# A change to a kernel

A Trainium2 kernel in raw Bass. Each change is traced through the code before it is run; then its result is given, and at the end why.

## The inputs

From the reference program:

~~~python
kernel_name = 'mk_conv_attn_hybrid_d4_conv_nchw256_r4_8990c9'
~~~

The reference program's inputs, by name, type and shape:

~~~text
x: float32 [32, 64, 16, 16]
L0_conv_dw0_w: float32 [64, 1, 3, 3]
L0_conv_dw0_s: float32 [64]
L0_conv_dw0_b: float32 [64]
L0_conv_f0_w1: float32 [128, 64, 1, 1]
L0_conv_f0_s1: float32 [128]
L0_conv_f0_b1: float32 [128]
L0_conv_f0_w2: float32 [64, 128, 1, 1]
L0_conv_f0_s2: float32 [64]
L0_conv_f0_b2: float32 [64]
L0_conv_wq: float32 [64, 64]
L0_conv_wkv: float32 [128, 64]
L0_conv_pos: float32 [1, 49, 64]
L0_conv_scale_p: float32 [1, 1, 64]
L0_conv_dwc_w: float32 [16, 1, 5, 5]
L0_conv_dwc_b: float32 [16]
L0_conv_proj_w: float32 [64, 64]
L0_conv_proj_b: float32 [64]
L0_conv_dw1_w: float32 [64, 1, 3, 3]
L0_conv_dw1_s: float32 [64]
L0_conv_dw1_b: float32 [64]
L0_conv_f1_w1: float32 [128, 64, 1, 1]
L0_conv_f1_s1: float32 [128]
L0_conv_f1_b1: float32 [128]
L0_conv_f1_w2: float32 [64, 128, 1, 1]
L0_conv_f1_s2: float32 [64]
L0_conv_f1_b2: float32 [64]
L1_conv_fc1_w: float32 [16, 64]
L1_conv_ln_g: float32 [16]
L1_conv_ln_b: float32 [16]
L1_conv_fc2_w: float32 [64, 16]
L1_conv_x_weight: float32 [1]
L2_attn_W_x: float32 [128, 64]
L2_attn_b_x: float32 [128]
L2_attn_W_slice: float32 [16, 16]
L2_attn_b_slice: float32 [16]
L2_attn_W_temp: float32 [1, 16]
L2_attn_b_temp: float32 [1]
L2_attn_W_out: float32 [64, 128]
L2_attn_b_out: float32 [64]
L2_ffn_U_i: float32 [64, 64]
L2_ffn_V_i: float32 [64, 64]
L2_ffn_b_i: float32 [64]
L2_ffn_U_f: float32 [64, 64]
L2_ffn_V_f: float32 [64, 64]
L2_ffn_b_f: float32 [64]
L2_ffn_U_c: float32 [64, 64]
L2_ffn_V_c: float32 [64, 64]
L2_ffn_b_c: float32 [64]
L2_ffn_U_o: float32 [64, 64]
L2_ffn_V_o: float32 [64, 64]
L2_ffn_b_o: float32 [64]
L3_attn_q_weight: float32 [64, 64]
L3_ffn_gate_w: float32 [64, 16]
L3_ffn_gate_b: float32 [16]
L3_ffn_w1: float32 [16, 64, 128]
L3_ffn_w2: float32 [16, 64, 128]
L3_ffn_w3: float32 [16, 128, 64]
~~~

## The kernel

This version passes the check below. Parts that the changes do not touch are left out, as marked.

~~~python
from contextlib import ExitStack
import numpy as np
import concourse.bass as bass
from concourse import mybir
ALU = mybir.AluOpType
ACT = mybir.ActivationFunctionType
AXX = mybir.AxisListType.X
F32 = mybir.dt.float32
F16 = mybir.dt.float16
BF16 = mybir.dt.bfloat16
P = 128
C = 64
B = 32
HB = B // 2
# ... lines 15 to 17 left out
TW = 512
# ... lines 19 to 28 left out
LAYOUT = {
# ... lines 30 to 33 left out
    "rest": dict(dw1_w=9, dw1_s=1, dw1_b=1, f1_w1=256, f1_s1=1, f1_b1=1, f1_w2=64, f1_s2=1, f1_b2=1,
                 center=128, mean=128, var_rows=4 * 8, spread=4 * 128, pair=128, fold=128, group16=128, fc1=32, ln_g=32, ln_b=32, fc2=128,
                 x_weight=1, eps5=1, lstm_half=1, w_x=256, b_x=1, w_slice=128, b_slice=1,
                 temp_rows=2 * 2 * HEADS, temp_spread=256, b_temp=1,
                 w_out=256, b_out=1, u_i=128, u_g=128, u_o=128, v_i=128, v_g=128, v_o=128,
                 lstm_b=128, gate_sel=384, q_w=128, gate_w=32, gate_b=32, idx_w=32),
}
def widths(chunk):
    return sum(LAYOUT[chunk].values())
# ... lines 43 to 55 left out
def tile_of(ap, t):
    return ap[:, bass.ds(t * TW, TW)]
def padded(ap, t, dy, dx):
    off = (1 + dy) * PADW + 1 + dx
    v = ap[:, bass.ds(t * (2 * PADI) + off, 2 * PADI)]
    return v.rearrange("p (a r c) -> p a r c", a=2, r=PADW)[:, :, 0:SIDE, 0:SIDE]
def conv_ffn_stage(nc, m, layer, out, stats=None):
# ... lines 63 to 68 left out
    with ExitStack() as c:
        def sb(name, shape, dt=F32):
            return c.enter_context(nc.sbuf_tensor(f"L{layer}_{name}", shape, dt))
# ... lines 72 to 92 left out
        def rows_of(t, q):
            off = (q // 3) * PADW + q % 3
            v = m.xpad[:, bass.ds(t * (2 * PADI) + off, 2 * PADI)].rearrange("p (r c) -> p r c", c=PADW)
# ... lines 96 to 98 left out
        if layer == 0:
            @block.sync
            def _(sp):
                xd = m.x.rearrange("(h g b) c n -> g h c b n", h=2, b=4)
                for g in range(4):
                    if g == 0:
                        sp.dma_start(m.chunk["conv0"][:], m.dram["conv0"]).then_inc(m.conv0_landed, 16)
# ... lines 106 to 108 left out
                for name, s in (("attn", m.attn_landed), ("rest", m.rest_landed)):
                    sp.dma_start(m.chunk[name][:], m.dram[name]).then_inc(s, 16)
# ... lines 111 to 161 left out
        def _(act):
            def first_tap(i):
                for k in range(2):
# ... lines 165 to 168 left out
                    act.activation(acc_rows(k), rows_of(t, 0), ACT.Identity, bias=dw_b[:, 0:1],
                                   scale=taps[:, 0:1]).then_inc(acc_ready, 1)
            def hidden(i):
                for k in range(2):
                    t = 2 * i + k
                    act.wait_ge(down_done, t + 1)
                    for h in range(2):
                        act.wait_ge(up_done, 2 * t + h + 1)
                        act.activation(hid[:, k, h, :], m.bank[2 + 2 * k + h][:], ACT.Relu, bias=b1[:, 0:1],
                                       scale=s1[:, 0:1]).then_inc(hid_ready, 1)
            def ffn_out(i):
                for k in range(2):
# ... lines 181 to 183 left out
                    act.activation(branch[:, k, :], m.bank[6 + k][:], ACT.Identity, bias=b2[:, 0:1],
# ... lines 185 to 200 left out
        def _(dve):
# ... lines 202 to 218 left out
            def finish(i):
# ... lines 220 to 224 left out
                for k in range(2):
                    t = 2 * i + k
                    if stats is not None:
                        dve.wait_ge(out_ready, t + 3)
                        for a in range(2):
                            o = out[:, bass.ds(t * TW + a * HW, HW)]
                            dve.bn_stats(stats[:, bass.ds(t * 2 + a, 1), :], o).then_inc(stat_ready, 1)
# ... lines 232 to 250 left out
def attention_stage(nc, m, x2):
# ... lines 252 to 260 left out
    with ExitStack() as c:
        def sb(name, shape, dt=F32):
            return c.enter_context(nc.sbuf_tensor(f"att_{name}", shape, dt))
# ... lines 264 to 268 left out
        bias = sb("bias", [P, 1])
# ... lines 270 to 289 left out
        bank = m.bank
# ... lines 291 to 339 left out
        def _(pe):
            def qkv(G):
# ... lines 342 to 345 left out
                pe.matmul(bank[0][:], p["ident"], pos[:, 0 if G < FULL else 1].unsqueeze(1).broadcast_to([P, GU, P]),
                          start=True, stop=False, skip_group_check=True)
                for j in range(GU):
                    x, o = xw[:, GU * (G % 4) + j, :], slice(j * P, (j + 1) * P)
                    pe.matmul(bank[0][:, o], x, wk[:], start=False, stop=True, skip_group_check=True)
# ... lines 351 to 390 left out
            def kv_mixed(G, j):
# ... lines 392 to 398 left out
                for a in range(2):
                    r = slice(SLOT * a, SLOT * (a + 1))
                    for h in range(2):
                        out = bank[2 + a][C * h:C * (h + 1), 0:MW]
                        pe.matmul(out, kn[r, G % 2, j * P + C * h:j * P + C * (h + 1)],
                                  valm[r, j, h].rearrange("p w n -> p (w n)"), start=True, stop=False,
                                  skip_group_check=True)
                        mm = pe.matmul(out.rearrange("p (w n) -> p w n", w=W)[:, :, C:HC],
                                       pad[r, 4, C * h:C * (h + 1)],
                                       p["padind"][r, :].rearrange("p (w n) -> p w n", w=W), start=False, stop=True,
                                       skip_group_check=True)
# ... lines 410 to 422 left out
            def attend_mixed(G, j):
# ... lines 424 to 429 left out
                for w in range(W):
                    for h in range(2):
                        for a in range(2):
                            r = slice(C * h, C * (h + 1))
                            mm = pe.matmul(bank[6 + h][SLOT * a:SLOT * (a + 1), j * HC:(j + 1) * HC],
                                           qtm[r, n % 2, a, w * SLOT:(w + 1) * SLOT], kvmm[r, n % 2, a, w, :],
                                           start=(w == 0), stop=(w == W - 1), skip_group_check=True)
# ... lines 437 to 488 left out
        def _(act):
# ... lines 490 to 494 left out
            act.activation(sc[:, 2, :], sc[:, 1, :], ACT.Ln, bias=1.0).then_inc(s["act_setup"], 1)
            act.activation(sc[:, 3, :], p["scale"], ACT.Relu).then_inc(s["act_setup"], 1)
            act.wait_ge(s["pe_setup"], 1)
            act.activation(bias[:], bank[7][:, 0:1], ACT.Identity, bias=p["proj_b"][:, 0:1])\
# ... lines 499 to 548 left out
            def finish_run(r):
# ... lines 550 to 559 left out
                for j in range(n):
                    act.wait_ge(s["proj_done"], done + j + 1)
                    act.activation(proj[:, GU * j * P:GU * (j + 1) * P], bank[YT_BANK[j]][:], ACT.Identity,
                                   bias=bias[:, 0:1]).then_inc(s["proj_ready"], 1)
# ... lines 564 to 593 left out
            def link(ins):
                count[0] += 1
                ins.then_inc(s["setup"], 1)
                dve.wait_ge(s["setup"], count[0])
# ... lines 598 to 731 left out
def whiten_stage(nc, m):
    p = m.par
    with ExitStack() as c:
        def sb(name, shape, dt=F32):
            return c.enter_context(nc.sbuf_tensor(f"wh_{name}", shape, dt))
# ... lines 737 to 751 left out
        half = sb("half", [P, C])
# ... lines 753 to 764 left out
        bank = m.bank
        @block.tensor
        def _(pe):
# ... lines 768 to 781 left out
            pe.matmul(bank[7][:, 0:P], zero[:], zero[:], start=True, stop=False, skip_group_check=True)
            with pe.Fori(0, TILES // 2) as i:
# ... lines 784 to 790 left out
                for k in range(2):
                    t = 2 * i + k
                    pe.wait_ge(s["xt_ready"], t + 3)
                    for q in range(4):
                        o = xt[:, k, q * P:(q + 1) * P]
                        mm = pe.matmul(bank[7][:, 0:P], o, o, start=False, stop=False, skip_group_check=True)
                    mm.then_inc(s["tile_gram"], 1)
            pe.matmul(bank[7][:, 0:P], zero[:], zero[:], start=False, stop=True, skip_group_check=True)\
# ... lines 799 to 811 left out
            with pe.Fori(0, TILES // 4) as i:
                for k in range(4):
# ... lines 814 to 816 left out
                    pe.matmul(bank[k + 1][:], wP[:], tile_of(m.xn, t), start=True, stop=True)\
                      .then_inc(s["app_done"], 1)
        @block.scalar
        def _(act):
# ... lines 821 to 827 left out
            act.activation(scal[:, 1:2], p["x_weight"], ACT.Sigmoid).then_inc(s["sig_ready"], 1)
            act.wait_ge(s["fc2_done"], 1)
            act.activation(gate[:], bank[4][:, 0:HB], ACT.Sigmoid).then_inc(s["sig_ready"], 1)
# ... lines 831 to 836 left out
            with act.Fori(0, HB // 4) as i:
                for k in range(4):
                    n = 4 * i + k
                    act.activation(m.xn[:, bass.ds(n * HW, HW)], m.xa[:, bass.ds(n * HW, HW)], ACT.Identity,
                                   scale=a[:, bass.ds(n, 1)], bias=b[:, bass.ds(n, 1)]).then_inc(s["x_ready"], 1)
            act.wait_ge(s["gate_ready"], 1)
            with act.Fori(0, TILES // 4) as i:
                for k in range(4):
                    t = 4 * i + k
                    act.wait_ge(s["out_ready"], t + 1)
                    for q in range(2):
                        n = 2 * t + q
                        act.activation(rest[:, k, q * HW:(q + 1) * HW], m.xa[:, bass.ds(n * HW, HW)], ACT.Identity,
                                       scale=ga[:, bass.ds(n, 1)], bias=gb[:, bass.ds(n, 1)])\
                           .then_inc(s["rest_ready"], 1)
        @block.vector
        def _(dve):
            count = [0]
            def link(ins):
                count[0] += 1
                ins.then_inc(s["dve_step"], 1)
                dve.wait_ge(s["dve_step"], count[0])
# ... lines 859 to 886 left out
            def two(v):
# ... lines 888 to 892 left out
            link(dve.tensor_reduce(hs[:, 0, :], two(h[:, 0, :]), AXX, ALU.add))
            link(dve.tensor_scalar(hs[:, 0, :], hs[:, 0, :], 1.0 / HD, None, ALU.mult))
            link(dve.tensor_tensor(two(h[:, 1, :]), two(h[:, 0, :]), over16(hs[:, 0, :]), ALU.subtract))
            link(dve.tensor_tensor(h[:, 2, :], h[:, 1, :], h[:, 1, :], ALU.mult))
            link(dve.tensor_reduce(hs[:, 1, :], two(h[:, 2, :]), AXX, ALU.add))
# ... lines 898 to 900 left out
            link(dve.tensor_tensor(two(h[:, 3, :]), two(h[:, 1, :]), over16(hs[:, 3, :]), ALU.mult))
# ... lines 902 to 907 left out
            with dve.Fori(0, TILES // 2) as i:
                for k in range(2):
                    t = 2 * i + k
                    dve.wait_ge(s["xt_done"], t + 1)
                    for q in range(2):
                        n = 2 * t + q
                        dve.tensor_scalar(xc[:, k, q * HW:(q + 1) * HW], m.xa[:, bass.ds(n * HW, HW)],
                                          a[:, bass.ds(n, 1)], bc[:, bass.ds(n, 1)], ALU.mult, ALU.add)\
# ... lines 916 to 929 left out
            link(dve.tensor_tensor(half[:], pw[:, 3, 0:C], pw[:, 3, C:P], ALU.add))
            link(dve.tensor_tensor(sigma[:].rearrange("p (h n) -> p h n", h=2),
                                   half[:].unsqueeze(1).broadcast_to([P, 2, C]),
# ... lines 933 to 960 left out
def layer_norm_stage(nc, m, prefix, out_tile):
    p = m.par
    R = 8
    with ExitStack() as c:
# ... lines 965 to 967 left out
        s = {n: sem(n) for n in ("warm", "zeroed", "centred", "sq_ready", "copied", "var_done", "std_ready",
                                 "inv_ready", "spread_done", "xn_ready")}
        block = c.enter_context(nc.Block())
        bank = m.bank
# ... lines 972 to 996 left out
        def _(act):
            act.activation(sq[:, 0, 0:1], p["ident"][:, 0:1], ACT.Sqrt).then_inc(s["warm"], 1)
            act.wait_ge(s["warm"], 1)
            for i in range(GROUPS):
# ... lines 1001 to 1008 left out
                act.activation(std[0:R, i, :], bank[4 + i][0:R, :], ACT.Sqrt, bias=m.eps5[0:R, 0:1])\
# ... lines 1010 to 1026 left out
def slice_attention_stage(nc, m):
    p = m.par
    LOG_NEG_LOG_EPS = float(np.log(-np.log(np.float32(1e-6)), dtype=np.float32))
    with ExitStack() as c:
        def sb(name, shape, dt=F32):
            return c.enter_context(nc.sbuf_tensor(f"sl_{name}", shape, dt))
# ... lines 1033 to 1049 left out
        bank = m.bank
        R = 2 * HEADS
        XP, XT, TM, LG, ET, GT, OB = bank[0], bank[1], bank[2], bank[3:5], bank[5], bank[6], bank[7]
        def run(engine, step):
            step(-2, 0, True, False, False, False)
            step(-1, 1, True, True, False, False)
            step(0, 0, True, True, True, False)
            with engine.Fori(0, TILES // 2 - 2) as i:
                for k in range(1, 3):
                    step(2 * i + k, k % 2, True, True, True, True)
            step(TILES - 3, 1, True, True, True, True)
            step(TILES - 2, 0, False, True, True, True)
            step(TILES - 1, 1, False, False, True, True)
            step(TILES, 0, False, False, False, True)
        @block.tensor
        def _(pe):
            def step(t, k, ahead, first, second, third):
                u = t + 1
                def project(h):
                    pe.wait_ge(s["xps_ready"], 2 * (t + 2) + h + 1)
                    pe.matmul(XP[:], p["w_x"][:, h * P:(h + 1) * P], tile_of(m.xn, t + 2),
# ... lines 1071 to 1143 left out
            run(pe, step)
        @block.scalar
        def _(act):
# ... lines 1147 to 1150 left out
            def step(t, k, ahead, first, second, third):
# ... lines 1152 to 1156 left out
                def exponentials(h):
                    act.wait_ge(s["negmax_ready"], 2 * t + h + 1)
                    act.wait_ge(s["o_done"], t + 1)
                    for b in range(2):
                        act.activation(ex[:, k, h, b * HW:(b + 1) * HW], logit[:, h, b * HW:(b + 1) * HW],
                                       ACT.Exp, bias=negmax[:, h, b:b + 1],
# ... lines 1163 to 1168 left out
                for h in range(2):
                    if ahead:
# ... lines 1171 to 1173 left out
                        act.activation(xps[:, h, :], XP[:], ACT.Identity, bias=p["b_x"][:, 0:1])\
# ... lines 1175 to 1179 left out
            run(act, step)
        @block.vector
        def _(dve):
# ... lines 1183 to 1188 left out
            def step(t, k, ahead, first, second, third):
# ... lines 1190 to 1217 left out
                    dve.wait_ge(s["max_ready"], n + 1)
                    dve.tensor_scalar(negmax[:, h, :], negmax[:, h, :], -1.0, None, ALU.mult)\
                       .then_inc(s["negmax_ready"], 1)
                def normaliser(j):
                    if j:
                        dve.wait_ge(s["f_step"], 6 * t + j)
                    else:
                        dve.wait_ge(s["ex_ready"], 4 * t + 8)
                    if j == 0:
                        ins = dve.reciprocal(f[:, 0, :], tot[:, k, :])
                    elif j == 1:
                        ins = dve.tensor_tensor(f[:, 1, :], tot[:, k, :], f[:, 0, :], ALU.mult)
                    elif j == 2:
                        ins = dve.tensor_scalar(f[:, 1, :], f[:, 1, :], 1e-5, None, ALU.add)
                    elif j == 3:
                        ins = dve.reciprocal(f[:, 2, :], f[:, 1, :])
                    elif j == 4:
                        ins = dve.tensor_tensor(f[:, 2, :], f[:, 2, :], f[:, 0, :], ALU.mult)
                    else:
                        ins = dve.tensor_tensor(f[:, 3, :], f[:, 2, :], f[:, 0, :], ALU.mult)
                    ins.then_inc(s["f_step"], 1)
                if first:
                    tokens(0)
                    inverse_temperatures()
                if third:
                    dve.wait_ge(s["o_done"], t + 2)
                    xa = tile_of(m.xa, t - 1)
                    dve.scalar_tensor_tensor(xa, OB[:], p["b_out"][:, 0:1], xa, ALU.add, ALU.add)\
                       .then_inc(s["out_ready"], 1)
                if second:
                    normaliser(0)
                if first:
                    tokens(1)
                if second:
                    normaliser(1)
                    dve.wait_ge(s["gt_done"], t + 3)
                    dve.wait_ge(s["bm_ready"], t + 1)
                    dve.tensor_tensor(gtm[:], GT[:].rearrange("p (n g) -> p n g", n=4),
                                      p["group16"].unsqueeze(1).broadcast_to([P, 4, P]), ALU.mult)\
                       .then_inc(s["gtm_ready"], 1)
                    normaliser(2)
                if first:
                    scaled(0)
                if second:
                    normaliser(3)
                if first:
                    largest(0)
                if second:
                    normaliser(4)
                if first:
                    scaled(1)
                if second:
                    normaliser(5)
                if first:
                    largest(1)
                if second:
                    dve.wait_ge(s["b_done"], t + 1)
                    dve.wait_ge(s["f_step"], 6 * t + 6)
                    dve.wait_ge(s["o_done"], t + 2)
                    dve.tensor_tensor(bm[:], OB[:].rearrange("p (n g) -> p n g", n=4),
                                      f[:, 3, :].unsqueeze(2).broadcast_to([P, 4, P]), ALU.mult)\
                       .then_inc(s["bm_ready"], 1)
            run(dve, step)
        @block.gpsimd
        def _(pool):
            pool.sem_inc(s["lt_done"], 2)
            pool.sem_inc(s["gt_done"], 2)
            pool.sem_inc(s["o_done"], 2)
def lstm_stage(nc, m):
    p = m.par
    STEPS = 8
    CH = STEPS * HB
    SC = 2.0 ** 12
    with ExitStack() as c:
        def sb(name, shape, dt=F32):
            return c.enter_context(nc.sbuf_tensor(f"ls_{name}", shape, dt))
        xn = m.xn_steps
        hs = sb("hs", [P, 2 * STEPS, HB])
        hx, unscale = sb("hx", [P, 2, STEPS, HB]), sb("unscale", [P, STEPS, HB])
        u = sb("u", [P, 3, P])
# ... lines 1298 to 1314 stand in the diff
            def o_of(b, step):
                return (bank[b][:, 2 * step * HB:2 * (step + 1) * HB].rearrange("p (g b) -> p g b", g=2),
                        bank[2 + b][:, step * HB:(step + 1) * HB])
            def prepare(chunk, b, part):
                two = bank[b][:, 0:2 * CH].rearrange("p (s g b) -> p s g b", s=STEPS, g=2)
                sel = p["gate_sel"][0:3, :].rearrange("p (s g b) -> p s g b", s=STEPS, g=3)
                x = xn[:, bass.ds(chunk * CH, CH)]
                if part == 0:
                    pe.matmul(two, bias[0:3, :], sel[:, :, 0:2, :], start=True, stop=False, skip_group_check=True)
                elif part < 3:
                    pe.matmul(two[:, :, part - 1, :], u[:, part - 1, :], x, start=False, stop=False,
                              skip_group_check=True)
                elif part == 3:
                    pe.matmul(bank[2 + b][:, 0:CH], bias[0:3, :], sel[:, :, 2, :], start=True, stop=False,
                              skip_group_check=True)
                else:
                    pe.matmul(bank[2 + b][:, 0:CH], u[:, 2, :], x, start=False, stop=False, skip_group_check=True)
            pe.wait_ge(s["u_ready"], 1)
            pe.wait_ge(s["zeros"], 1)
            for part in range(5):
                prepare(0, 0, part)
            with pe.Fori(0, HW // (2 * STEPS)) as i:
                for b in range(2):
                    for q in range(STEPS):
                        t = 2 * STEPS * i + STEPS * b + q
                        pe.wait_ge(s["h1_ready"], t + 1)
                        ig, o = o_of(b, q)
                        for part in range(3):
                            for g in range(3):
                                pe.matmul(ig[:, g, :] if g < 2 else o, vp[part][:, g, :], h1[:],
                                          start=False, stop=False, skip_group_check=True)
                        pe.wait_ge(s["h2_ready"], t + 1)
                        for g in range(3):
# ... lines 1348 to 1355 stand in the diff
        def _(act):
            act.activation(tc[:, 0:1], p["ident"][:, 0:1], ACT.Tanh).then_inc(s["warm"], 1)
            with act.Fori(0, HW // (2 * STEPS)) as i:
# ... lines 1359 to 1372 stand in the diff
            pool.memset(unscale[:], 1.0 / SC).then_inc(s["split_step"], 1)
            pool.wait_ge(s["split_step"], 1)
            with pool.Fori(0, HW // (2 * STEPS)) as i:
                for b in range(2):
                    j = 2 * i + b
                    pool.wait_ge(s["h32_ready"], STEPS * (j + 1))
                    pool.tensor_tensor(hx[:, b], hs[:, STEPS * b:STEPS * (b + 1), :], unscale[:], ALU.mult)\
                        .then_inc(s["scaled"], 1)
                    pool.wait_ge(s["scaled"], j + 3)
                    x = xa_bt[:, :, bass.ds(STEPS * j, STEPS)]
                    pool.tensor_tensor(x, hx[:, b].rearrange("p s b -> p b s"), x, ALU.add).then_inc(s["out_ready"], 1)
        @block.vector
        def _(dve):
            count = [0]
            def link(ins):
# ... lines 1388 to 1405 stand in the diff
            dve.sem_inc(s["zeros"], 1)
            dve.sem_inc(s["h1_ready"], 1)
            dve.sem_inc(s["h2_ready"], 1)
            dve.sem_inc(s["hc_ready"], 1)
            with dve.Fori(0, HW // (2 * STEPS)) as i:
                for b in range(2):
# ... lines 1412 to 1426 stand in the diff
                        h32 = hs[:, STEPS * b + q, :]
                        dve.tensor_tensor(h1[:], og[:], tc[:], ALU.mult).then_inc(s["h1_ready"], 1)
# ... lines 1429 to 1435 stand in the diff
    with ExitStack() as c:
        def sb(name, shape, dt=F32):
            return c.enter_context(nc.sbuf_tensor(f"sg_{name}", shape, dt))
        sem = c.enter_context(StageSemaphores(nc, "sg"))
        x = sb("x", [P, 2, TW])
        qz = sb("qz", [P, 2, 2, TW])
        xt = sb("xt", [P, 2, TW])
        att = sb("att", [P, 4, TW])
        names = "zeroed warm x_ready q_done q_ready xt_done xt_ready s_done att_ready v_done out_ready".split()
        s = {n: sem(n) for n in names}
        block = c.enter_context(nc.Block())
        bank = m.bank
        SB = (6, 7, 3, 2)
        def run(engine, step):
            step(-1, 1, True, False)
            with engine.Fori(0, TILES // 2 - 1) as i:
                for k in range(2):
                    step(2 * i + k, k, True, True)
            step(TILES - 2, 0, True, True)
            step(TILES - 1, 1, False, True)
        @block.gpsimd
        def _(pool):
            pool.sem_inc(s["v_done"], 8)
            with pool.Fori(0, TILES // 2) as i:
                for k in range(2):
                    t = 2 * i + k
                    pool.wait_ge(s["v_done"], 4 * t + 4)
                    pool.tensor_copy(x[:, k, :], tile_of(m.xn, t)).then_inc(s["x_ready"], 1)
        @block.tensor
        def _(pe):
            def step(t, k, prepare, attend):
                u = t + 1
                def scores(n):
                    h, b = n // 2, n % 2
                    pe.wait_ge(s["att_ready"], 4 * t + n + 1)
                    for q in range(2):
                        mm = pe.matmul(bank[SB[n]][:, q * HW:(q + 1) * HW],
                                       x[:, k, (2 * b + q) * P:(2 * b + q + 1) * P],
                                       qz[:, k, h, b * HW:(b + 1) * HW], start=True, stop=True)
                    mm.then_inc(s["s_done"], 1)
                def values(n):
                    h, b = n // 2, n % 2
                    pe.wait_ge(s["att_ready"], 4 * t + n + 5)
                    for q in range(2):
                        mm = pe.matmul(bank[k][C * h:C * (h + 1), b * HW:(b + 1) * HW],
                                       xt[:, k, (2 * b + q) * P + C * h:(2 * b + q) * P + C * (h + 1)],
                                       att[:, n, q * HW:(q + 1) * HW], start=(q == 0), stop=(q == 1))
                    mm.then_inc(s["v_done"], 1)
                if attend:
                    pe.wait_ge(s["q_ready"], 2 * t + 3)
                    scores(0)
                    scores(1)
                if prepare:
                    pe.wait_ge(s["x_ready"], u + 1)
                    pe.wait_ge(s["q_ready"], 2 * u + 1)
                    pe.matmul(bank[4][:], p["q_w"], x[:, 1 - k, :], start=True, stop=True).then_inc(s["q_done"], 1)
                if attend:
                    scores(2)
                    scores(3)
                if prepare:
                    pe.wait_ge(s["xt_ready"], u + 1)
                    for q in range(4):
                        mm = pe.transpose(bank[5][:, q * P:(q + 1) * P], x[:, 1 - k, q * P:(q + 1) * P], p["ident"])
                    mm.then_inc(s["xt_done"], 1)
                if attend:
                    pe.wait_ge(s["xt_ready"], t + 2)
                    pe.wait_ge(s["out_ready"], t + 1)
                    for n in range(4):
                        values(n)
            run(pe, step)
        @block.scalar
        def _(act):
            act.sem_inc(s["q_ready"], 1)
            act.sem_inc(s["att_ready"], 4)
            act.activation(att[:, 0, 0:1], p["ident"][:, 0:1], ACT.Sigmoid).then_inc(s["warm"], 1)
            act.wait_ge(s["warm"], 1)
            act.wait_ge(s["zeroed"], 1)
            def step(t, k, prepare, attend):
                u = t + 1
                def weights(n):
                    act.wait_ge(s["s_done"], 4 * t + n + 1)
                    act.wait_ge(s["v_done"], 4 * t + n + 1 + 4)
                    act.activation(att[:, n, :], bank[SB[n]][:], ACT.Sigmoid).then_inc(s["att_ready"], 1)
# ... lines 1519 to 1530 left out
            run(act, step)
        @block.vector
        def _(dve):
# ... lines 1534 to 1536 left out
            def step(t, k, prepare, attend):
# ... lines 1538 to 1546 left out
            run(dve, step)
def route_stage(nc, m):
    p = m.par
    G = TILES * 4 * 2
    with ExitStack() as c:
        def sb(name, shape, dt=F32):
            return c.enter_context(nc.sbuf_tensor(f"ro_{name}", shape, dt))
# ... lines 1554 to 1559 left out
        names = "warm gate_done lg_ready exp_in e_ready step d_ready dt_done "\
# ... lines 1561 to 1563 left out
        bank = m.bank
        @block.tensor
        def _(pe):
            for t in range(TILES):
                if t >= 2:
                    pe.wait_ge(s["lg_ready"], t - 1)
                for q in range(4):
                    mm = pe.matmul(bank[4 + t % 2][:, q * 2 * E:(q + 1) * 2 * E],
                                   m.xn[:, t * TW + q * P:t * TW + (q + 1) * P], p["gate_w"], start=True, stop=True)
# ... lines 1573 to 1583 left out
        def _(act):
            act.activation(top[:, 3, 0:1], p["ident"][:, 0:1], ACT.Exp).then_inc(s["warm"], 1)
            act.wait_ge(s["warm"], 1)
# ... lines 1587 to 1599 left out
        def _(dve):
# ... lines 1601 to 1607 left out
            def link(ins):
                count[0] += 1
                ins.then_inc(s["step"], 1)
                dve.wait_ge(s["step"], count[0])
# ... lines 1612 to 1635 left out
def expert_stage(nc, m):
# ... lines 1637 to 1640 left out
    with ExitStack() as c:
        def sb(name, shape, dt=F32):
            return c.enter_context(nc.sbuf_tensor(f"ex_{name}", shape, dt))
# ... lines 1644 to 1646 left out
        part, acc = sb("part", [P, 2, 2, TW]), sb("acc", [P, 2, TW])
        s = {n: sem(n) for n in ("warm", "up1_done", "up2_done", "gated_ready", "hid_ready", "down_done",
# ... lines 1649 to 1681 left out
        def _(pool):
            for t in range(TILES):
                if t >= 2:
                    pool.wait_ge(stored[t % 2], 32 * (t // 2))
                for e in range(E):
# ... lines 1687 to 1689 left out
                    pool.tensor_tensor(acc[:, t % 2, :], part[:, (e // 2) % 2, e % 2, :],
# ... lines 1691 to 1693 left out
        def _(pe):
            def up(G, j):
# ... lines 1696 to 1700 left out
                elif j < 4:
# ... lines 1702 to 1705 left out
                for h in range(2):
                    r = slice(C * h, C * (h + 1))
                    mm = pe.matmul(pair_of_up(G, j)[:, h * TW:(h + 1) * TW],
                                   m.w12[r, (2 * e + w) * HID:(2 * e + w + 1) * HID],
                                   m.xn[r, t * TW:(t + 1) * TW], start=True, stop=True)
# ... lines 1711 to 1730 left out
        def _(act):
            act.activation(gated[:, 0, 0:1], p["ident"][:, 0:1], ACT.Silu).then_inc(s["warm"], 1)
            act.wait_ge(s["warm"], 1)
# ... lines 1734 to 1740 left out
        def _(dve):
# ... lines 1742 to 1748 left out
            def weigh(G, r):
# ... lines 1750 to 1755 left out
                dve.tensor_tensor(part[:, r], pair_of_down(G, r)[:].rearrange("p (e n) -> p e n", e=2),
# ... lines 1757 to 1766 left out
def param_views(m):
    views = {}
    for chunk, cols in LAYOUT.items():
        at = 0
        for name, n in cols.items():
            views[name] = m.chunk[chunk][:, at:at + n]
            at += n
    return views
def build(nc, x, dram, out):
    m = Mem()
    m.x, m.dram, m.out = x, dram, out
    with ExitStack() as c:
        m.chunk = {n: c.enter_context(nc.sbuf_tensor(f"par_{n}", [P, widths(n)], F32)) for n in LAYOUT}
# ... lines 1780 to 1784 left out
        m.bank = [m.wide[k // 2][:, k % 2 * TW:(k % 2 + 1) * TW] for k in range(8)]
# ... lines 1786 to 1795 left out
        m.xn = m.xpad[:, 0:COLS]
        whiten_stage(nc, m)
        def normed(t):
            return tile_of(m.xn, t).rearrange("p (b t) -> p b t", b=2)
        layer_norm_stage(nc, m, "ln2", normed)
        slice_attention_stage(nc, m)
        CH = 8 * HB
        with nc.sbuf_tensor("xn_steps", [P, COLS + CH], F32) as xn_steps:
# ... lines 1804 to 1814 left out
def both(w, cols=None):
    o = np.zeros((2 * w.shape[0], 2 * w.shape[1]), w.dtype)
# ... lines 1817 to 1823 left out
def by_half(w):
    o = np.zeros((P, 2 * w.shape[1]), w.dtype)
# ... lines 1826 to 1828 left out
def out_by_half(w):
    o = np.zeros((w.shape[0], 2 * P), w.dtype)
# ... lines 1831 to 1833 left out
def padded_rows(a, n=P):
    o = np.zeros((n, a.shape[1]), a.dtype)
    o[:a.shape[0]] = a
    return o
def lay_out(v):
# ... lines 1839 to 1854 left out
    pos = np.zeros((P, P), f)
# ... lines 1856 to 1865 left out
    pos_m, wind, padind = np.zeros((P, P), f), np.zeros((P, 5), f), np.ones((WR * WR, 5), f)
# ... lines 1867 to 1874 left out
    def convolution(tokens):
        toep = np.zeros((P, HD, P), f)
        for _, _, n, to, ro, co in tokens:
            for _, _, k, at, ri, ci in tokens:
                if k == n and abs(ri - ro) <= 2 and abs(ci - co) <= 2:
                    for a in range(2):
                        toep[SLOT * a + at, :, SLOT * a + to] = w[:, ri - ro + 2, ci - co + 2]
# ... lines 1882 to 1894 left out
    half = (i[:, None] // C == np.arange(8)[None, :] % 2)
    tile = np.arange(8)[None, :] // 2
    q["var_rows"] = np.concatenate([(half & (tile == k)) / f(C) for k in range(4)], 1).astype(f)
    q["spread"] = np.concatenate([padded_rows((half & (tile == k)).T.astype(f)) for k in range(4)], 1)
# ... lines 1899 to 1917 left out
    lstm_b = np.zeros((3, P), f)
    for n, g in enumerate(("i", "c", "o")):
        q["u_" + "igo"[n]] = both(v[f"L2_ffn_U_{g}"])
        q["v_" + "igo"[n]] = both(v[f"L2_ffn_V_{g}"])
        lstm_b[n] = np.tile(v[f"L2_ffn_b_{g}"], 2)
    q["lstm_b"] = padded_rows(lstm_b)
    q["lstm_half"] = padded_rows(np.array([[0.5], [1.0], [0.5]], f))
# ... lines 1925 to 1931 left out
    for chunk, cols in LAYOUT.items():
        for name, n in cols.items():
            assert q[name].shape == (P, n), (name, q[name].shape)
        arrays[chunk] = np.concatenate([q[name] for name in cols], 1)
# ... lines 1936 to 1939 left out
def heads8(w):
    o = np.zeros((P, P), w.dtype)
# ... lines 1942 to 1957 left out
~~~

## The check

Each version is built for the chip and then run in the instruction-level simulator with its race detector on. The run must end, and the outputs must be finite and agree with the reference within bounds. A version can fail by a data race, a semaphore race, a deadlock, NaN or inf, wrong values, a read of memory that it has not written, or a refusal by the build. The simulator fills memory that was never written with NaN and refuses most reads of bytes that still belong to an earlier tile. The race detector takes semaphore waits and drains, with what follows from them, as order. Queue order serves between TensorE's matmuls and transposes, except in the row-tile case below; on another engine it does not order a compute instruction's write after an earlier compute instruction's read, whatever the distance. It also counts as data races, when nothing orders them, two engines on one PSUM bank and 32-partition quadrant, reads included; two matmuls from different row tiles of one tiling mode into one bank and quadrant; and two Pool instructions in which different Q7 cores both read or both write the same 16 partitions, the cores being counted from each operand's start partition. A wait on an engine's compute instruction covers its earlier compute instructions. Most reads of SBUF or PSUM bytes last written under another tensor's name are refused, padding included.

## Change 1, to the kernel above

~~~diff
--- before.py
+++ after.py
@@ -1298,17 +1298,18 @@
         bias = sb("bias", [P, P])
         vs, rest = sb("vs", [P, 3, P]), sb("rest", [P, 3, P])
         vp = [sb(f"v{k}", [P, 3, P], BF16) for k in range(3)]
-        gates, ig, cell, hc, tc = (sb("gates", [P, 3, HB]), sb("ig", [P, HB]), sb("cell", [P, HB]),
-                                   sb("hc", [P, HB]), sb("tc", [P, HB]))
+        terms, cells = sb("terms", [P, 2, HB, 2]), sb("cells", [P, HB, 2])
+        to, tc = sb("to", [P, HB]), sb("tc", [P, HB])
         og = sb("og", [P, HB])
         h1, h2 = sb("h1", [P, HB], F16), sb("h2", [P, HB], F16)
-        names = ("split_step w_step u_ready zeros warm z_done zo_done o_ready "
-                 "gates_ready ig_ready cell_ready tc_ready og_ready h1_ready h32_ready h2_ready hc_ready "
+        names = ("split_step w_step u_ready zeros warm zi_done zg_done zo_done o_ready "
+                 "gates_ready cell_ready tc_ready og_ready h1_ready h32_ready h2_ready hc_ready "
                  "scaled out_ready").split()
         sem = c.enter_context(StageSemaphores(nc, "ls"))
         s = {n: sem(n) for n in names}
         block = c.enter_context(nc.Block())
         bank = m.bank
+        cell, hc = cells[:, :, 1], terms[:, 1, :, 1]
         xa_bt = m.xa[:].rearrange("p (b t) -> p b t", b=HB)
         @block.tensor
         def _(pe):
@@ -1348,8 +1349,7 @@
                             for part in range(2):
                                 mm = pe.matmul(ig[:, g, :] if g < 2 else o, vp[part][:, g, :], h2[:],
                                                start=False, stop=(part == 1), skip_group_check=True)
-                            if g:
-                                mm.then_inc(s["z_done"] if g == 1 else s["zo_done"], 1)
+                            mm.then_inc((s["zi_done"], s["zg_done"], s["zo_done"])[g], 1)
                         if q < 5:
                             prepare(2 * i + b + 1, 1 - b, q)
         @block.scalar
@@ -1359,14 +1359,17 @@
                 for b in range(2):
                     for q in range(STEPS):
                         t = 2 * STEPS * i + STEPS * b + q
-                        act.wait_ge(s["z_done"], t + 1)
-                        act.activation(gates[:, 0:2, :], bank[b][:, 2 * q * HB:2 * (q + 1) * HB].rearrange(
-                            "p (g b) -> p g b", g=2), ACT.Tanh).then_inc(s["gates_ready"], 1)
+                        act.wait_ge(s["zi_done"], t + 1)
+                        act.activation(terms[:, 1, :, 0], bank[b][:, 2 * q * HB:(2 * q + 1) * HB], ACT.Sigmoid)\
+                           .then_inc(s["gates_ready"], 1)
+                        act.wait_ge(s["zg_done"], t + 1)
+                        act.activation(terms[:, 0, :, 1], bank[b][:, (2 * q + 1) * HB:(2 * q + 2) * HB], ACT.Tanh)\
+                           .then_inc(s["gates_ready"], 1)
                         act.wait_ge(s["zo_done"], t + 1)
-                        act.activation(gates[:, 2, :], bank[2 + b][:, q * HB:(q + 1) * HB], ACT.Tanh)\
+                        act.activation(to[:], bank[2 + b][:, q * HB:(q + 1) * HB], ACT.Sigmoid)\
                            .then_inc(s["o_ready"], 1)
                         act.wait_ge(s["cell_ready"], t + 1)
-                        act.activation(tc[:], cell[:], ACT.Tanh).then_inc(s["tc_ready"], 1)
+                        act.activation(tc[:], cell, ACT.Tanh).then_inc(s["tc_ready"], 1)
         @block.gpsimd
         def _(pool):
             pool.sem_inc(s["scaled"], 2)
@@ -1388,18 +1391,18 @@
                 count[0] += 1
                 ins.then_inc(s["w_step"], 1)
                 dve.wait_ge(s["w_step"], count[0])
+            dve.memset(terms[:], 0.0)
+            dve.memset(cells[:], 0.0)
             for g, n in enumerate("igo"):
-                half = 1.0 if n == "g" else 0.5
-                dve.tensor_scalar(u[:, g, :], p[f"u_{n}"], half, None, ALU.mult)
-                dve.tensor_scalar(vs[:, g, :], p[f"v_{n}"], half / SC, None, ALU.mult)
-            link(dve.tensor_scalar(bias[0:3, :], p["lstm_b"][0:3, :], p["lstm_half"][0:3, :], None, ALU.mult))
+                dve.tensor_copy(u[:, g, :], p[f"u_{n}"])
+                dve.tensor_scalar(vs[:, g, :], p[f"v_{n}"], 1.0 / SC, None, ALU.mult)
+            link(dve.tensor_copy(bias[0:3, :], p["lstm_b"][0:3, :]))
             link(dve.tensor_copy(vp[0][:], vs[:]))
             link(dve.tensor_tensor(rest[:], vs[:], vp[0][:], ALU.subtract))
             link(dve.tensor_copy(vp[1][:], rest[:]))
             link(dve.tensor_tensor(vs[:], rest[:], vp[1][:], ALU.subtract))
             dve.tensor_copy(vp[2][:], vs[:])
             dve.memset(xn[:, COLS:COLS + CH], 0.0)
-            dve.memset(hc[:], 0.0)
             dve.memset(h1[:], 0.0)
             link(dve.memset(h2[:], 0.0))
             dve.sem_inc(s["u_ready"], 1)
@@ -1412,15 +1415,14 @@
                     dve.wait_ge(s["scaled"], 2 * i + b + 1)
                     for q in range(STEPS):
                         t = 2 * STEPS * i + STEPS * b + q
-                        dve.wait_ge(s["gates_ready"], t + 1)
-                        dve.scalar_tensor_tensor(ig[:], gates[:, 0, :], 1.0, gates[:, 1, :], ALU.add, ALU.mult)\
-                           .then_inc(s["ig_ready"], 1)
-                        dve.wait_ge(s["ig_ready"], t + 1)
+                        dve.wait_ge(s["gates_ready"], 2 * t + 2)
                         dve.wait_ge(s["hc_ready"], t + 1)
-                        dve.scalar_tensor_tensor(cell[:], ig[:], 0.5, hc[:], ALU.mult, ALU.add)\
+                        dve.tensor_tensor_scan(cells[:].rearrange("p b k -> p (b k)"),
+                                               terms[:, 0].rearrange("p b k -> p (b k)"),
+                                               terms[:, 1].rearrange("p b k -> p (b k)"), 0.0, ALU.mult, ALU.add)\
                            .then_inc(s["cell_ready"], 1)
                         dve.wait_ge(s["o_ready"], t + 1)
-                        dve.tensor_scalar(og[:], gates[:, 2, :], SC / 2, SC / 2, ALU.mult, ALU.add)\
+                        dve.tensor_scalar(og[:], to[:], SC, None, ALU.mult)\
                            .then_inc(s["og_ready"], 1)
                         dve.wait_ge(s["tc_ready"], t + 1)
                         dve.wait_ge(s["og_ready"], t + 1)
@@ -1429,7 +1431,7 @@
                         dve.tensor_tensor(h32, og[:], tc[:], ALU.mult).then_inc(s["h32_ready"], 1)
                         dve.wait_ge(s["h32_ready"], t + 1)
                         dve.tensor_tensor(h2[:], h32, h1[:], ALU.subtract).then_inc(s["h2_ready"], 1)
-                        dve.scalar_tensor_tensor(hc[:], h32, 1.0 / SC, cell[:], ALU.mult, ALU.mult)\
+                        dve.scalar_tensor_tensor(hc, h32, 1.0 / SC, cell, ALU.mult, ALU.mult)\
                            .then_inc(s["hc_ready"], 1)
 def sigmoid_attention_stage(nc, m):
     p = m.par
~~~

### Trace

1. Inventory of the diff, in order.
- Allocation: `gates` [P,3,HB] and `ig` go. `terms` [P,2,HB,2], `cells` [P,HB,2] and `to` [P,HB] arrive. `cell` and `hc` become views `cells[:, :, 1]` and `terms[:, 1, :, 1]`.
- Semaphores: `z_done` and `ig_ready` go; `zi_done` and `zg_done` arrive.
- PE: each gate group now increments its own semaphore, including g = 0.
- ACT: one Tanh over two gates in `bank[b]` becomes a Sigmoid over the i columns after `zi_done` and a Tanh over the g columns after `zg_done`. The o gate becomes a Sigmoid into `to`.
- DVE setup: memsets of `terms` and `cells`; the halvings of `u`, `vs` and `bias` go; the memset of `hc` goes.
- DVE loop: two instructions become one `tensor_tensor_scan`; `og` is `to * SC`; `hc` is written through the view.

2. Space and names. `terms` is 2*16*2*4 = 256 bytes per partition, `cells` 128, `to` 64: 448 in all. Removed are `gates` 192 and `ig`, `cell`, `hc` at 64 each: 384. `tc` stays. Growth is 64 bytes. The semaphore list loses two names and gains two, so the count stays at 19.

3. Arithmetic of the scan. The flattened order is b, then k. For k = 0, data0 is `terms[:,0,:,0]`, zero from the memset and never rewritten, and data1 is the sigmoid of i. The state becomes 0*previous + i = i. For k = 1, data0 is tanh(g) and data1 is `hc`, giving g*i + hc. That lands in `cells[:, :, 1]`, which is `cell`. The old form was 0.5*(tanh(zi/2)+1)*tanh(zg) + hc, the same value, because sigmoid(z) = 0.5*(tanh(z/2)+1). The weights and bias lose their halves to match. `og` was SC/2*(tanh+1) and is now SC*sigmoid. The values agree on this reading.

4. First writes. `terms` and `cells` are set by DVE before the first `link`, whose wait covers them. The first ACT write to `terms` follows `zi_done`, which PE raises only after `pe.wait_ge(s["u_ready"], 1)`, and DVE raises `u_ready` after the links. The first scan reads `hc` as zero from that memset. Every byte is written under its own name before it is read.

5. Counts of the new waits. `gates_ready` gains 2 per step and DVE waits for 2t+2: 2 at t = 0, 4 at t = 1, 2*HW at the last step t = HW-1. Both increments come from ACT. `hc_ready` starts at 1 by `sem_inc` and step t needs t+1, so at t = 5 the five earlier `hc` writes are complete. `zi_done`, `zg_done` and `zo_done` each gain 1 per step against waits of t+1.

6. Reuse of the SBUF buffers. Does the ACT write to `terms[:, 1, :, 0]` at t+1 meet the scan's read at t? PE at t+1 waits for `h1_ready`, and `h1` at t follows `tc_ready`, which follows `cell_ready` from the scan, so it is ordered. The `hc` write into `terms` sits behind `tc_ready`, hence behind the scan. The next scan overwrites `cells` only after `hc_ready`, which covers the `hc` instruction's read, and after `tc_ready` for ACT's read. `to` is rewritten after `h1_ready`, which follows the `og_ready` wait. All close.

7. PSUM placement. `o_of(b, q)` puts i and g in `bank[b][:, 2*step*HB:2*(step+1)*HB]`, and o in `bank[2 + b]`. With HB = 16 and q = 0, i occupies columns 0..15 of `bank[b]` and g columns 16..31. `m.bank` slices are TW = 512 fp32 columns, one 2 KiB bank each. So i and g share one bank, on all 128 partitions and hence all four quadrants.

8. Is anything between ACT's read of i and PE's writes of g? After `pe.wait_ge(s["h2_ready"], t + 1)` PE runs, for t = 0, b = 0: g = 0, parts 0 and 1 into `bank[0]` columns 0..15, the last one raising `zi_done` to 1; then at once g = 1, parts 0 and 1 into `bank[0]` columns 16..31, raising `zg_done`; then g = 2 into `bank[2]`. The group loop has no wait between g = 0 and g = 1.
ACT meanwhile passes `act.wait_ge(s["zi_done"], t + 1)` at 1 and reads `bank[b][:, 2 * q * HB:(2 * q + 1) * HB]`, which is `bank[0]` columns 0..15. It does not wait for `zg_done` until its next instruction. Thus ACT's read of `bank[0]` and PE's g = 1 writes into `bank[0]` have no order either way.

9. Do disjoint columns save it? The Trainium skill's page on PSUM says a PE write and a ScalarE read on the same bank and quadrant collide even at disjoint columns, with a `PSUM_COLLISION` error and damaged data. The check counts two engines on one bank and quadrant as a data race. The removed code raised `z_done` only at g == 1, when PE had moved on to `bank[2 + b]`; that protection went with it.

10. Is the conflict confined to one step? At q = 3 of b = 1 the same pair occurs in `bank[1]`, columns 96..111 against 112..127, and again at the last t. The second ACT read, after `zg_done`, meets only PE's g = 2 writes in `bank[2 + b]` and `prepare` into bank `1 - b` and its partner, so it is clean. The o read in `bank[2 + b]` follows `zo_done`; `prepare` parts 3 and 4 then write `bank[2 + (1 - b)]`, another bank.

11. Operand legality. The scan takes SBUF inputs starting at partition 0, so their quadrants match; ACT writes fp32 at a stride of two elements; `hc` and `cell` are plain views. No printed line shows a refusal.

12. Weighing. Values, counts and SBUF ordering hold. The one fault is step 8: unordered PE writes and an ACT read in the same bank and quadrants on every time step, independent of schedule. The forecast is a data race in the form of a PSUM bank conflict.

Verdict before the run: it fails with a data race (chance of passing: 4 in 100).

### Result

The version failed with a data race.

~~~text
PsumBankConflict: PSUM bank conflict (core 0): Activation READ(wide0) and the earlier PE WRITE(wide0) both use PSUM bank 0, partitions 0-31, and nothing orders them: the earlier instruction is PE instruction #1343 and engine Activation is only synchronized with PE instructions through #1341.
Prior Instruction I-5052 :  PE Matmult out=[dt.float32@wide0_set+16:[[1024, 128], [1, 16]]] in=[dt.float16@ls_h2_set:[[16, 128], [1, 16]], dt.bfloat16@ls_v1_set+128:[[384, 128], [1, 128]]] start_tensor_calc=False stop_tensor_calc=True tile_size=(128, 128) tile_position=(0, 0)  update:S[ls_zg_done]++1
Current Instruction I-5383 : ACT Activation wait:S[ls_zi_done]>=R[Activation_tmp_5380] out=[dt.float32@ls_terms_set+32:[[64, 128], [2, 16]]] in=[dt.float32@wide0_set:[[1024, 128], [1, 16]], 0, 1, 0] func=ActivationFunctionType.Sigmoid  update:S[ls_gates_ready]++1
~~~

## Trying a fix

Step 8 found this fault. PE #1343 writes `wide0` from column 16 and raises `ls_zg_done`; Activation reads from column 0 after `ls_zi_done`, ordered only through #1341. The repair must put `zg_done` before the Sigmoid; PE's next group is in `bank[2 + b]`.

~~~diff
--- before.py
+++ after.py
@@ -1361,7 +1361,7 @@
                         t = 2 * STEPS * i + STEPS * b + q
                         act.wait_ge(s["zi_done"], t + 1)
+                        act.wait_ge(s["zg_done"], t + 1)
                         act.activation(terms[:, 1, :, 0], bank[b][:, 2 * q * HB:(2 * q + 1) * HB], ACT.Sigmoid)\
                            .then_inc(s["gates_ready"], 1)
-                        act.wait_ge(s["zg_done"], t + 1)
                         act.activation(terms[:, 0, :, 1], bank[b][:, (2 * q + 1) * HB:(2 * q + 2) * HB], ACT.Tanh)\
                            .then_inc(s["gates_ready"], 1)
~~~

Both ACT reads of `bank[b]` now follow the last g matmul, and PE cannot return to that bank in the next step before `h1_ready`, which follows `tc_ready`. Counts stay the same and no space is added. The remaining risk is a hidden second fault: the Sigmoid of step t+1 is unordered with the `hc` write of step t. They interleave in `terms` but share no bytes, so this should pass. Chance of passing: 88 in 100.

The patched version passed the check.

The run confirms that ordering the Sigmoid after `zg_done` removes the bank conflict and that the change's scan, views and memsets pass the check; the patched version was not run on a chip. The patch cures the fault. It gives up the i Sigmoid's overlap with the g matmuls and leaves the `zi_done` wait redundant. The "must" of the try is too strong: placing i and g in separate banks, through `o_of`, `prepare` and ACT's reads, could also remove the bank conflict and keep that overlap.

## Why change 1 failed

The rule is in the check's statement, and the Trainium skill's PSUM page supports it: two engines may not use one PSUM bank and 32-partition quadrant unordered, even at disjoint columns.

The passing kernel had the shared bank too. One `z_done`, raised at g == 1, covered both gates.

By the skill page an overlapping PE write and ScalarE read raise `PSUM_COLLISION` and damage the read, so on a chip this version can end with that error and wrong values; it was not run there.

The trace in hindsight. The forecast was right, and by the true cause. Steps 7 to 9 decided it: the shared bank, no wait between g = 0 and g = 1, and a collision rule that ignores columns. Recounted, these hold: 448 against 384 bytes, 19 semaphores, waits of 2t+2, columns 96..111 against 112..127. Step 3 assumed how `tensor_tensor_scan` combines its state, and step 11 assumed the operands are legal. The patched version keeps the same scan, views and `terms` memsets and passes, which settles the values and the build for the simulator.

To carry over. When one completion signal is split into several so that a reader may start earlier, check which PSUM bank the producer writes next. A read by another engine must be ordered against every write into the same bank and quadrant, whatever the columns: either the reader waits for the last of those writes, or the producer holds its next write until the read is done.
